# A change to a kernel

A Trainium2 kernel in raw Bass. Each change is traced through the code before it is run; then its result is given, and at the end why.

## The inputs

From the reference program:

~~~python
kernel_name = 'mk_gnn_ffn_d1_gnn_r8_1f9429'
~~~

The reference program's inputs, by name, type and shape:

~~~text
x: float32 [2500, 256]
src: int32 [42500]
dst: int32 [42500]
L0_gnn_Wq: float32 [256, 256]
L0_gnn_bq: float32 [256]
L0_gnn_Wk: float32 [256, 256]
L0_gnn_bk: float32 [256]
L0_gnn_Wv: float32 [256, 256]
L0_gnn_bv: float32 [256]
L0_gnn_Wskip: float32 [256, 256]
L0_gnn_bskip: float32 [256]
L0_gnn_gamma: float32 [256]
L0_gnn_beta_ln: float32 [256]
L0_ffn_W_gat: float32 [256, 16]
L0_ffn_att_src: float32 [4, 4]
L0_ffn_att_dst: float32 [4, 4]
L0_ffn_b_gat: float32 [16]
L0_ffn_ln_gamma: float32 [16]
L0_ffn_ln_beta: float32 [16]
L0_ffn_W1: float32 [4, 256, 512]
L0_ffn_b1: float32 [4, 512]
L0_ffn_W2: float32 [4, 512, 256]
L0_ffn_b2: float32 [4, 256]
L0_ffn_edge_index: int32 [2, 131072]
~~~

## The kernel

This version passes the check below. Parts that the changes do not touch are left out, as marked.

~~~python
from contextlib import ExitStack
import concourse.bass as bass
from concourse import mybir
from concourse.alu_op_type import AluOpType as ALU
F32 = mybir.dt.float32
BF16 = mybir.dt.bfloat16
I32 = mybir.dt.int32
U32 = mybir.dt.uint32
ACT = mybir.ActivationFunctionType
AX_X = mybir.AxisListType.X
ds = bass.ds
N = 2500
# ... lines 13 to 15 left out
T = 125
NT = N // T
SEG = 500
NSEG = N // SEG
TPS = SEG // T
KC = D // 128
NEXP = 4
F = 512
FC = F // 128
LN_EPS = 1e-5
NEG = -1e30
NEG_FLOOR = -1e20
QSCALE = C ** -0.5
W = 2
PA, PB = 125, 128
EA, EB = 42500, 131072
LA, LB = W * PA, W * PB
GPA, GPB = 10, 8
CA, CB = W * GPA, W * GPB
NBA, NBB = EA // (LA * GPA), EB // (LB * GPB)
# ... lines 36 to 41 stand in the diff
SEG_ORDER = [1, 2, 3, 4, 0]
def build(nc, x, src_a, dst_a, Wq, bq, Wk, bk, Wv, bv, Wskip, bskip, gamma, beta, Wgat, att_src, att_dst,
          b_gat, g_gamma, g_beta, W1, b1, W2, b2, edge_index, out):
    ctx = ExitStack()
    with ctx:
        def sb(name, shape, dt=F32):
# ... lines 48 to 55 stand in the diff
        ident = sb("ident", [128, 128])
        ones_row = sb("ones_row", [1, 128])
        spare_a = sb("spare_a", [128, CA])
        spare_b = sb("spare_b", [128, CB])
        order_a = sb("order_a", [128, W, LB], BF16)
        order_b = sb("order_b", [128, W, LB], BF16)
        eps = sb("eps", [128, 1])
        tiny = sb("tiny", [128, 1])
        KA = sb("KA", [128, NBA * CA])
        KB = sb("KB", [128, NBB * CB])
        keyrow_b = sb("keyrow_b", [128, RING_B, GPB * LB])
        weight_a = sb("weight_a", [128, RING_A, CA])
        weight_b = sb("weight_b", [128, RING_B, CB])
        cell_a = sb("cell_a", [128, RING_A, CA], U32)
        cell_b = sb("cell_b", [128, RING_B, CB], U32)
        shift = sb("shift", [128, CA])
        moved = sb("moved", [128, CA])
        X = sb("X", [128, NT, D])
        QK = sb("QK", [128, 2 * KC * N])
        VS = sb("VS", [128, 2 * NT * D])
        qT = QK[:, 0:KC * N].rearrange("p (k n) -> p k n", k=KC)
        kT = QK[:, KC * N:2 * KC * N].rearrange("p (k n) -> p k n", k=KC)
        S_all = QK[:, 0:H * N].rearrange("p (h n) -> p h n", h=H)
# ... lines 79 to 90 left out
        counts = sb("counts", [128, N])
        mask = sb("mask", [128, N], BF16)
        lnc = sb("lnc", [128, N])
        L = [sb(f"L{i}", [128, N]) for i in range(2)]
        PT = sb("PT", [128, 4, SEG])
# ... lines 96 to 121 left out
        wqk = L[0][:, 1024:2048].rearrange("p (w k n) -> p w k n", w=2, k=KC)
        wvs = L[1][:, 1024:2048].rearrange("p (k n) -> p k n", k=KC)
        ints = [L[0][:, 0:1024].bitcast(I32), L[1][:, 0:1024].bitcast(I32)]
        rowkey = [counts[:, 0:1024], lnc[:, 0:1024]]
        rowtmp = [counts[:, 1024:2048], lnc[:, 1024:2048]]
        dummyrow = mask[:, 0:2048].bitcast(F32)
        out_of_range = QK[:, 1024:2048]
        equal = hid[:].rearrange("p a f n -> p (a f n)").bitcast(BF16).rearrange("p (c n) -> p c n", c=4)
        keyrow_a = [counts, lnc]
        spare_rows = keyrow_b[:].rearrange("p s n -> p (s n)")
        LB4 = [L[0], L[1], spare_rows[:, 0:N], spare_rows[:, N:2 * N]]
        zeros = PT[:, :, :].rearrange("p a b -> p (a b)")
        QA = EA // 500
        const_ready = sem("const_ready")
        zeros_ready = sem("zeros_ready")
        ea_loaded = sem("ea_loaded")
        eb_loaded = sem("eb_loaded")
        x_loaded = sem("x_loaded")
        w_loaded = sem("w_loaded")
        zero_a = [sem(f"zero_a{i}") for i in range(2)]
        zero_b = [sem(f"zero_b{i}") for i in range(2)]
        keystep = sem("keystep")
        rowkeys_ready = sem("rowkeys_ready")
        keycols_done = sem("keycols_done")
        keycols_ready = sem("keycols_ready")
        keys_stored_a = sem("keys_stored_a")
        keys_stored_b = sem("keys_stored_b")
        row_a = [sem(f"row_a{j}") for j in range(RING_A)]
        row_b = [sem(f"row_b{j}") for j in range(RING_B)]
        step_a = sem("step_a")
        step_b = sem("step_b")
        cells_a = sem("cells_a")
        cells_b = sem("cells_b")
        landed_a = [sem(f"landed_a{i}") for i in range(2)]
        landed_b = [sem(f"landed_b{i}") for i in range(2)]
        vstep = sem("vstep")
        rs_ready = sem("rs_ready")
        dev_ready = sem("dev_ready")
        xn_ready = sem("xn_ready")
        xn_turned = sem("xn_turned")
# ... lines 162 to 166 left out
        def attention_sems(g):
            names = ["half_loaded", "counts_loaded", "mask_ready", "ln_ready", "lnc_ready", "vs", "qk_done", "masked",
# ... lines 169 to 180 left out
        gvar = sem("gvar")
        gdev = sem("gdev")
        gmax = sem("gmax")
        gexp = sem("gexp")
        gate_ready = sem("gate_ready")
        e_xn = sem("e_xn")
        e_turned = sem("e_turned")
        e_xt = sem("e_xt")
        e_hid = sem("e_hid")
        e_act = sem("e_act")
        e_out = sem("e_out")
        e_step = sem("e_step")
        stored = sem("stored")
        CONSTANTS = 13
        passed = sem("passed")
        def wait_apart(eng, s, value):
# ... lines 197 to 211 stand in the diff
            sp.dma_start(ints[0][0:QA, 512:1012], src_a.rearrange("(q f) -> q f", q=QA)).then_inc(ea_loaded, 16)
            edges_b = edge_index.rearrange("two (q f) -> two q f", q=128)
            sp.dma_start(ints[1][:, :], edges_b[1]).then_inc(eb_loaded, 16)
            sp.dma_start(QK[:, 0:1024].bitcast(I32), edges_b[0]).then_inc(eb_loaded, 16)
            sp.dma_start(X[0:T], x.rearrange("(t p) d -> p t d", p=T)).then_inc(x_loaded, 16)
            def weights(dst, src_ap, slow=False):
                sp.dma_start(dst, src_ap, allow_slow_non_contiguous=slow).then_inc(w_loaded, 16)
            def spread(row, p):
                return row.rearrange("(a n) -> a n", a=1).broadcast_to([p, row.shape[0]])
            weights(wqk[:, 0], Wq.rearrange("(k p) n -> p k n", p=128))
            weights(wqk[:, 1], Wk.rearrange("(k p) n -> p k n", p=128))
            weights(wvs[:, :, 0:D], Wv.rearrange("(k p) n -> p k n", p=128))
            weights(wvs[:, :, D:2 * D], Wskip.rearrange("(k p) n -> p k n", p=128))
            weights(bvs[:, 0:D], bv.rearrange("(a n) -> a n", a=1))
            weights(bvs[:, D:2 * D], bskip.rearrange("(a n) -> a n", a=1))
            weights(bqk[:, 0], bq.rearrange("(k p) -> p k", p=128), True)
            weights(bqk[:, 1], bk.rearrange("(k p) -> p k", p=128), True)
            weights(wg_sb[:], Wgat.rearrange("(k p) n -> p k n", p=128))
            weights(rows_ln[:, 0], spread(gamma, 128))
            weights(rows_ln[:, 1], spread(beta, 128))
            weights(att[:, 0], spread(att_src.rearrange("h e -> (h e)"), 128))
            weights(att[:, 1], spread(att_dst.rearrange("h e -> (h e)"), 128))
            weights(gat_rows[:, 0], spread(b_gat, 128))
            weights(gat_rows[:, 1], spread(g_gamma, 128))
# ... lines 236 to 243 stand in the diff
            sp.dma_start(keys_b.rearrange("(q f) -> q f", q=128), rowkey[1]).then_inc(keys_stored_b, 16)
            def load_rows(keys, batch, dst, P, n, done):
                row = keys[ds(batch * n, n)].rearrange("(a n) -> a n", a=1).broadcast_to([P, n])
                sp.dma_start(dst, row).then_inc(done, 16)
            def rows_a(batch, slot):
                load_rows(keys_a, batch, keyrow_a[slot][0:PA, :], PA, GPA * LA, row_a[slot])
            def rows_b(batch, slot):
                load_rows(keys_b, batch, keyrow_b[:, slot, :], PB, GPB * LB, row_b[slot])
            sp.wait_ge(keys_stored_a, 16)
            sp.wait_ge(keys_stored_b, 16)
            sp.wait_ge(keycols_done, 2)
            for j in range(RING_A):
                rows_a(j, j)
            for j in range(RING_B):
                rows_b(j, j)
            with sp.Fori(1, (NBA - 1) // RING_A) as i:
                for j in range(RING_A):
                    sp.wait_ge(cells_a, RING_A * (i - 1) + j + 1)
                    rows_a(RING_A * i + j, j)
            sp.wait_ge(cells_a, NBA - RING_A)
            rows_a(NBA - 1, 0)
# ... lines 265 to 272 stand in the diff
            load_counts(tables_a, 1, a, 1)
            def tile_a(t, first, last):
                if first:
                    for n in range(B_EARLY - RING_B):
                        sp.wait_ge(cells_b, n + 1)
                        rows_b(RING_B + n, n)
                for j in range(RING_B):
                    n = B_EARLY + RING_B * t + j
                    sp.wait_ge(cells_b, n - RING_B + 1)
                    rows_b(n, (B_EARLY + j) % RING_B)
                    if j == 1 and not first and not last:
                        load_counts(tables_a, t + 1, a, t + 1)
            tile_a(0, True, False)
            with sp.Fori(1, NT - 1) as t:
                tile_a(t, False, False)
            tile_a(NT - 1, False, True)
            sp.wait_ge(landed_b[0], LANDED_B)
            sp.wait_ge(landed_b[1], LANDED_B)
            sp.wait_ge(a["lnc_ready"], NT)
            load_counts(tables_b, 0, b, None)
# ... lines 293 to 296 left out
            sp.dma_start(S_all[0:T], s_rows.rearrange("h t p -> h (t p)").rearrange("(a h) n -> a h n", a=1)
                         .broadcast_to([T, H, N])).then_inc(s_loaded, 16)
# ... lines 299 to 303 left out
            load_counts(tables_b, 1, b, 1)
            with sp.Fori(1, NT - 1) as t:
                load_counts(tables_b, t + 1, b, t + 1)
            with sp.Fori(0, NT) as t:
                sp.wait_ge(e_step, 2 * NEXP * (t + 1))
                sp.dma_start(out[ds(t * T, T), :], y[0:T, :]).then_inc(stored, 16)
            sp.wait_ge(stored, 16 * NT)
        @block.gpsimd
        def _(pool):
            pool.memset(zeros, 0.0).then_inc(zeros_ready, 1)
# ... lines 314 to 320 left out
            pool.iota(spare_a[:].rearrange("p (g c) -> p g c", c=W), pattern=[[0, GPA], [PA, W]], base=DUMMY, channel_multiplier=1,
                      allow_small_or_imprecise_dtypes=True).then_inc(const_ready, 1)
            pool.iota(spare_b[:].rearrange("p (g c) -> p g c", c=W), pattern=[[0, GPB], [PB, W]], base=DUMMY, channel_multiplier=1,
# ... lines 324 to 326 left out
            pool.memset(ones_row[:], 1.0).then_inc(const_ready, 1)
            pool.memset(qz[:], 0.0).then_inc(qz_zeroed, 1)
            pool.wait_ge(const_ready, 10)
            pool.affine_select(out=ident[:], in_=ident[:], compare_op=ALU.not_equal, fill=1.0, base=0,
                               pattern=[[-1, 128]], channel_multiplier=1).then_inc(const_ready, 1)
            for m, P in ((order_a, PA), (order_b, PB)):
                pool.affine_select(out=m[:], in_=m[:], compare_op=ALU.is_ge, fill=EARLIER, base=0,
                                   pattern=[[-P, W], [1, LB]], channel_multiplier=-1).then_inc(const_ready, 1)
            def scatter(tables, P, slot_cells, slot_weights, groups, landed, before):
                for g in range(groups):
                    i = g % len(tables)
                    if before[i] is not None or g >= len(tables):
                        wait_apart(pool, landed[i], 16 * W * (g // len(tables)) + (0 if before[i] is None else before[i]))
                    for c in range(W * g, W * g + W):
                        pool.indirect_dma_start(
# ... lines 342 to 375 stand in the diff
                    pool.wait_ge(landed_a[1], LANDED_A[1])
                    add_counts(tables_a, 0, a)
                scatter_b(n, n % RING_B, n == 0)
            def beside_tile(t, last):
                if not last:
                    add_counts(tables_a, t + 1, a)
                for j in range(RING_B):
                    scatter_b(B_EARLY + RING_B * t + j, (B_EARLY + j) % RING_B)
            with pool.Fori(0, NT - 1) as t:
                beside_tile(t, False)
            beside_tile(NT - 1, True)
            with pool.Fori(0, NT) as t:
                add_counts(tables_b, t, b)
        def turn_and_sum(pe, sems, tiles, v, vpar, h, src_tile, M, first, o_free):
            pe.wait_ge(sems["exp_done"], v + 1)
# ... lines 391 to 415 left out
        def keep_turned(act, sems, v, vpar, first, segs=range(NSEG)):
# ... lines 417 to 428 left out
        def _(pe):
            pe.wait_ge(const_ready, CONSTANTS)
            pe.wait_ge(rowkeys_ready, 1)
            for c in range(4):
                last = pe.transpose(S[0:PA, 0, c * QA:(c + 1) * QA], rowkey[0][0:QA, c * PA:(c + 1) * PA],
# ... lines 434 to 463 left out
            with pe.Fori(1, NT) as t:
# ... lines 465 to 478 left out
                wait_apart(pe, a["o_kept"], H * t + H)
                for h in range(H):
                    last = pe.transpose(S[0:T, 0, h * C:(h + 1) * C], oT[0:C, h, :], ident[0:C, 0:C])
                last.then_inc(a["epi1"], 1)
            def epi2(t):
                pe.wait_ge(a["xn2_ready"], t + 1)
                for k in range(KC):
                    last = pe.transpose(S[:, 0, k * T:(k + 1) * T], xn[0:T, k * 128:(k + 1) * 128],
                                        ident[0:T, 0:T])
                last.then_inc(a["epi2"], 1)
            def epi3(t):
                pe.wait_ge(a["xt2_ready"], t + 1)
                for k in range(KC):
                    last = pe.matmul(S[0:T, 0, 0:16], xt[:, k, :], wg_sb[:, k, :], start=(k == 0), stop=(k == KC - 1))
                last.then_inc(a["epi3"], 1)
# ... lines 494 to 504 stand in the diff
                        epi2(t - 1)
                        lent = (a["xt2_ready"], t)
                    logits(t, h, not (first and h == 0), lent)
                    if not (first and h == 0):
                        v = H * t + h - 1
                        turn_and_sum(pe, a, L, v, h + 3, (h + 3) % 4, values_a, C, first and h == 1,
                                     None if first or (second and h == 0) else v - 3)
                if not first:
                    pe.wait_ge(a["masked"], H * t + H)
                    epi3(t - 1)
            pe.wait_ge(proj_kept, 2 * NT)
            tile_a(0, True, False)
            tile_a(1, False, True)
            with pe.Fori(2, NT) as t:
                tile_a(t, False, False)
# ... lines 520 to 540 left out
            with pe.Fori(1, NT) as t:
# ... lines 542 to 558 left out
                    last.then_inc(e_hid, 1)
                def output(e):
                    pe.wait_ge(e_act, NEXP * t + e + 1)
                    if not (first and e < 2):
                        pe.wait_ge(e_step, 2 * (NEXP * t + e - 2) + 1)
                    for f in range(FC):
                        last = pe.matmul(S[0:T, 3 + e % 2, 0:D], hid[:, e % 2, f, 0:T], w2_sb[:, e, f, :],
                                         start=(f == 0), stop=(f == FC - 1))
                    last.then_inc(e_out, 1)
                hidden(0)
                for e in range(NEXP):
                    if e + 1 < NEXP:
                        hidden(e + 1)
                    output(e)
            experts(0, True)
            with pe.Fori(1, NT) as t:
# ... lines 575 to 580 stand in the diff
            act.wait_ge(keycols_done, 2)
            kb = KB[:].rearrange("p (q c) -> p c q", c=8)
# ... lines 583 to 605 stand in the diff
                               bias=nmr[0:T, ds(t, 1)], scale=rs[0:T, ds(t, 1)]).then_inc(xn_ready, 1)
                act.wait_ge(xn_turned, t + 1)
                if not first:
                    act.wait_ge(proj_done, 2 * t)
                act.activation(xt[:], TP[0][:, 0:KC * T].rearrange("p (k n) -> p k n", k=KC), ACT.Copy).then_inc(xt_ready, 1)
                act.wait_ge(proj_done, 2 * t + 1)
                for w, dst_ap, sc in ((0, qT, 1.0), (1, kT, 1.0)):
                    for m in range(KC):
                        last = act.activation(dst_ap[:, m, ds(t * T, T)], S[:, 3, (w * KC + m) * T:(w * KC + m + 1) * T],
                                              ACT.Identity, bias=bqk[:, w, m:m + 1], scale=sc)
                last.then_inc(proj_kept, 1)
                act.wait_ge(proj_done, 2 * t + 2)
                act.activation(VS[0:T].rearrange("p (w t d) -> p w t d", w=2, t=NT)[:, :, ds(t, 1), :]
                               .rearrange("p w t d -> p w (t d)"),
                               S[0:T, 4, :].rearrange("p (w d) -> p w d", w=2), ACT.Copy).then_inc(proj_kept, 1)
# ... lines 621 to 626 stand in the diff
                    act.wait_ge(a["qk_done"], H * (t - 1) + h + 1)
                act.activation(qz[r:r + C, h, :], qT[r:r + C, h // 2, ds(t * T, T)], ACT.Copy, scale=QSCALE)\
                   .then_inc(a["qz_ready"], 1)
            def keep_sums(v, h, wait):
                act.wait_ge(a["av_done"], NSEG * (v + 1))
                if wait is not None:
                    act.wait_ge(a["epi1"], wait)
                act.activation(oT[0:C, h, :], O[0:C, h * T:(h + 1) * T], ACT.Copy).then_inc(a["o_kept"], 1)
            def logs(sems, t):
                act.wait_ge(sems["mask_ready"], t + 1)
                act.activation(counts[0:T], counts[0:T], ACT.Ln, bias=tiny[0:T]).then_inc(sems["ln_ready"], 1)
            def turn_copy(t):
                act.wait_ge(a["epi2"], t + 1)
                act.activation(xt[:], S[:, 0, 0:KC * T].rearrange("p (k n) -> p k n", k=KC), ACT.Copy)\
                   .then_inc(a["xt2_ready"], 1)
            def gelu_of(t):
                act.wait_ge(a["y_ready"], t + 1)
                act.activation(y[0:T], y[0:T], ACT.Gelu).then_inc(a["gelu_done"], 1)
                for i in range(2):
                    act.wait_ge(a["var_ready"], 2 * t + 1 + i)
                    act.activation(sm[0:T, 2 + 4 * i:3 + 4 * i], sm[0:T, 1 + 4 * i:2 + 4 * i], ACT.Sqrt, bias=eps[0:T])\
                       .then_inc(a["dev_done"], 1)
            def tile_a(t, first, last):
                for h in range(H):
                    if h == 3 and not first:
                        turn_copy(t - 1)
                    if not (first and h == 0):
                        keep_turned(act, a, H * t + h - 1, h + 3, first and h == 1)
                    exps(act, a, L, H * t + h, h)
                    if not (first and h == 0):
                        second = isinstance(t, int) and t == 1 and h == 0
                        keep_sums(H * t + h - 1, (h + 3) % 4,
                                  None if first or second else (t if h else t - 1))
                    if not last:
# ... lines 661 to 667 stand in the diff
            for h in range(H):
                copy_q(0, h, False)
            logs(a, 0)
            tile_a(0, True, False)
            tile_a(1, False, False)
            with act.Fori(2, NT - 1) as t:
                tile_a(t, False, False)
            tile_a(NT - 1, False, True)
            keep_turned(act, a, H * NT - 1, 3, False)
            keep_sums(H * NT - 1, 3, NT - 1)
            gelu_of(NT - 1)
            turn_copy(NT - 1)
            act.wait_ge(s_turned, 1)
            act.activation(sT[0:H * NT, :], S[0:H * NT, 0, 0:T], ACT.Copy).then_inc(s_kept, 1)
            def keep_sums_b(t, first):
                act.wait_ge(b["av_done"], NSEG * H * (t + 1))
# ... lines 684 to 702 left out
            with act.Fori(2, NT - 1) as t:
# ... lines 704 to 725 left out
            with act.Fori(1, NT) as t:
                experts(t, False)
        @block.vector
        def _(v):
# ... lines 730 to 735 left out
            def make_keys(i, dst_i, src_i, P, width):
                key, tmp = rowkey[i][0:P, 0:width], rowtmp[i][0:P, 0:width]
                step(v.tensor_scalar(tmp, dst_i, float(N), None, ALU.min), keystep)
                step(v.tensor_scalar(key, src_i, float(N - 1), None, ALU.min), keystep)
                step(v.scalar_tensor_tensor(key, tmp, float(N), key, ALU.mult, ALU.add), keystep)
                spare = dummyrow[0:P, 0:width]
                outside = out_of_range[0:P, 0:width]
                step(v.tensor_scalar(outside, tmp, float(N), None, ALU.is_ge), keystep)
                step(v.tensor_tensor(tmp, spare, key, ALU.subtract), keystep)
                step(v.tensor_tensor(tmp, tmp, outside, ALU.mult), keystep)
                v.tensor_tensor(key, key, tmp, ALU.add).then_inc(rowkeys_ready, 1)
# ... lines 747 to 751 left out
            def compare(batch, rows, K, order, spare, P, groups, loaded, loaded_by, stepper, cells, weights, done,
# ... lines 753 to 758 left out
                n, width = W * groups, W * P
                for c in range(n):
                    g = c // W
                    if c >= 4:
                        v.wait_ge(stepper, batch * (n + 2) + c - 3)
                    v.scalar_tensor_tensor(equal[0:P, c % 4, 0:width], rows[0:P, g * width:(g + 1) * width],
                                           K[0:P, ds(batch * n + c, 1)], order[0:P, c % W, 0:width],
                                           ALU.is_equal, ALU.mult, accum_out=weights[0:P, c:c + 1])\
                     .then_inc(stepper, 1)
                v.wait_ge(stepper, batch * (n + 2) + n)
                v.tensor_tensor(shift[0:P, 0:n], spare[0:P], K[0:P, ds(batch * n, n)], ALU.subtract).then_inc(stepper, 1)
                v.wait_ge(stepper, batch * (n + 2) + n + 1)
                v.scalar_tensor_tensor(moved[0:P, 0:n], weights[0:P], EARLIER, shift[0:P, 0:n], ALU.is_ge, ALU.mult)\
                 .then_inc(stepper, 1)
                v.wait_ge(stepper, batch * (n + 2) + n + 2)
                v.tensor_tensor(cells[0:P], moved[0:P, 0:n], K[0:P, ds(batch * n, n)], ALU.add).then_inc(done, 1)
            def compare_a(batch, slot, turn, landed, before):
                compare(batch, keyrow_a[slot], KA, order_a, spare_a, PA, GPA, row_a[slot], 16 * (turn + 1), step_a,
                        cell_a[:, slot], weight_a[:, slot], cells_a, landed, before)
# ... lines 778 to 785 stand in the diff
            v.wait_ge(x_loaded, 16)
            for t in range(NT):
                step(v.bn_stats(stats[0:T], X[0:T, t, :]))
                if t < NT - 1:
                    step(v.bn_aggr(mv[0:T, t, :], stats[0:T]))
            v.bn_aggr(mv[0:T, NT - 1, :], stats[0:T]).then_inc(rs_ready, 1)
            v.wait_ge(dev_ready, 1)
            step(v.reciprocal(rs[0:T], rs[0:T]))
            step(v.tensor_tensor(nmr[0:T], mv[0:T, :, 0], rs[0:T], ALU.mult))
            v.tensor_scalar(nmr[0:T], nmr[0:T], -1.0, None, ALU.mult).then_inc(rs_ready, 1)
# ... lines 796 to 807 stand in the diff
            def mask_of(sems, t, first):
                v.wait_ge(sems["counts_loaded"], 32 * (t + 1))
                if not first:
                    v.wait_ge(sems["lnc_ready"], t)
                v.tensor_scalar(mask[0:T], counts[0:T], 0.0, NEG, ALU.is_equal, ALU.mult).then_inc(sems["mask_ready"], 1)
            def lnc_of(sems, t):
                v.wait_ge(sems["ln_ready"], t + 1)
                v.tensor_tensor(lnc[0:T], mask[0:T], counts[0:T], ALU.add).then_inc(sems["lnc_ready"], 1)
            def row_max(sems, u, t, tile_L, h, in0, warm, close_last):
                wait_apart(v, sems["lnc_ready"], t + 1)
                v.tensor_tensor_reduce(out=tile_L[0:T].rearrange("p (s n) -> p s n", s=NSEG), in0=in0,
                                       in1=lnc[0:T].rearrange("p (s n) -> p s n", s=NSEG), scale=1.0, scalar=NEG,
                                       op0=ALU.add, op1=ALU.max, accum_out=mx[0:T, h:h + 1]).then_inc(sems["masked"], 1)
                if close_last:
                    denominators(sems, t - 1)
# ... lines 823 to 828 left out
            def divide_a(t):
                v.wait_ge(a["epi1"], t + 1)
                skip = SK[0:T, ds(t, 1), :].rearrange("p a d -> p (a d)")
                for h in range(H):
                    last = v.scalar_tensor_tensor(y[0:T, h * C:(h + 1) * C], S[0:T, 0, h * C:(h + 1) * C],
                                                  rden[0:T, h:h + 1], skip[:, h * C:(h + 1) * C], ALU.mult, ALU.add)
                last.then_inc(a["y_ready"], 1)
            def finish_a(t):
                n = [0]
                def link(ins):
                    n[0] += 1
                    ins.then_inc(a["vs"], 1)
                    wait_apart(v, a["vs"], LINKS * t + n[0])
                v.wait_ge(a["gelu_done"], t + 1)
                link(v.bn_stats(stats[0:T], y[0:T]))
                v.bn_aggr(sm[0:T, 0:2], stats[0:T]).then_inc(a["var_ready"], 1)
                v.wait_ge(a["dev_done"], 2 * t + 1)
                link(v.reciprocal(sm[0:T, 3:4], sm[0:T, 2:3]))
                link(v.tensor_scalar(z[0:T], y[0:T], sm[0:T, 0:1], sm[0:T, 3:4], ALU.subtract, ALU.mult))
                link(v.tensor_tensor(z[0:T], z[0:T], rows_ln[0:T, 0], ALU.mult))
                link(v.tensor_tensor(z[0:T], z[0:T], rows_ln[0:T, 1], ALU.add))
                xrow = X[0:T, ds(t, 1), :].rearrange("p a d -> p (a d)")
                link(v.tensor_tensor(xrow, z[0:T], xrow, ALU.add))
                link(v.bn_stats(stats[0:T], xrow))
                v.bn_aggr(sm[0:T, 4:6], stats[0:T]).then_inc(a["var_ready"], 1)
                v.wait_ge(a["dev_done"], 2 * t + 2)
                link(v.reciprocal(sm[0:T, 7:8], sm[0:T, 6:7]))
                v.tensor_copy(rs[0:T, ds(t, 1)], sm[0:T, 7:8])
                v.tensor_copy(mv[0:T, ds(t, 1), 0:1].rearrange("p a b -> p (a b)"), sm[0:T, 4:5])
                v.tensor_scalar(xn[0:T], xrow, sm[0:T, 4:5], sm[0:T, 7:8], ALU.subtract, ALU.mult)\
                 .then_inc(a["xn2_ready"], 1)
                assert n[0] == LINKS
            def keep_h(t):
                v.wait_ge(a["epi3"], t + 1)
                hrow = HV[0:T, ds(t, 1), :].rearrange("p a d -> p (a d)")
                v.tensor_copy(hrow, S[0:T, 0, 0:16])
                for i in range(2):
                    last = v.tensor_tensor(prod[0:T, i], S[0:T, 0, 0:16], att[0:T, i], ALU.mult)
                last.then_inc(b["x2_ready"], 1)
                v.wait_ge(b["x2_ready"], t + 1)
                v.tensor_reduce(s_all[0:T, :, ds(t, 1)].rearrange("p h a -> p (h a)"),
                                prod[0:T, 0].rearrange("p (h e) -> p h e", h=H), AX_X, ALU.add)
                v.tensor_reduce(t_all[0:T, ds(t, 1), :].rearrange("p a h -> p (a h)"),
                                prod[0:T, 1].rearrange("p (h e) -> p h e", h=H), AX_X, ALU.add).then_inc(a["h_kept"], 1)
            def denominators(sems, t):
                v.wait_ge(sems["exp_done"], H * t + H)
                v.tensor_scalar(rden[0:T], den[0:T], 1e-16, None, ALU.add).then_inc(sems["summed"], 1)
                v.wait_ge(sems["summed"], 2 * t + 1)
                v.reciprocal(rden[0:T], rden[0:T]).then_inc(sems["summed"], 1)
                v.wait_ge(sems["summed"], 2 * t + 2)
            PLACES = {0: 0, 1: 1, 2: None, 3: 2}
# ... lines 880 to 886 stand in the diff
                        v.wait_ge(a["turned"], NSEG * (u - 1))
# ... lines 888 to 895 stand in the diff
                    if first and h == 0:
                        for n in range(RING_B, B_EARLY):
                            compare_late(n, n - RING_B, 1)
                    j = PLACES[h]
# ... lines 900 to 905 stand in the diff
            lnc_of(a, 0)
            tile_a(0, True, False)
            with v.Fori(1, NT - 1) as t:
                tile_a(t, False, False)
            tile_a(NT - 1, False, True)
            denominators(a, NT - 1)
            divide_a(NT - 1)
            finish_a(NT - 1)
            keep_h(NT - 1)
            def diagonal(t):
                v.wait_ge(b["counts_loaded"], 32 * (t + 1))
                block_t = counts[0:T, ds(t * T, T)]
                v.tensor_tensor(block_t, block_t, ident[0:T, 0:T], ALU.add).then_inc(b["y_ready"], 1)
                v.wait_ge(b["y_ready"], t + 1)
            def read_sums(t):
                v.wait_ge(b["epi1"], t + 1)
                for h in range(H):
                    last = v.tensor_scalar(agg[0:T, ds(t, 1), h * NEXP:(h + 1) * NEXP].rearrange("p a e -> p (a e)"),
                                           S[0:T, 1, h * NEXP:(h + 1) * NEXP], rden[0:T, h:h + 1], None, ALU.mult)
                last.then_inc(b["agg_read"], 1)
            def tile_b(t, first, last):
                for h in range(H):
# ... lines 928 to 931 left out
                    v.tensor_scalar(e, S_all[0:T, h, :], t_all[0:T, ds(t, 1), h:h + 1].rearrange("p a b -> p (a b)"),
                                    None, ALU.add).then_inc(b["vs"], 1)
# ... lines 934 to 950 left out
            with v.Fori(1, NT - 1) as t:
# ... lines 952 to 956 left out
            def over_tiles(row16):
                return row16.rearrange("p (a n) -> p a n", a=1).broadcast_to([T, NT, 16])
            def over_cols(col, n):
                return col.rearrange("p (t a) -> p t a", a=1).broadcast_to([T, NT, n])
# ... lines 961 to 963 left out
            step(v.tensor_tensor(G, G, over_tiles(gat_rows[0:T, 0]), ALU.add), gstep)
            step(v.tensor_reduce(mean, G, AX_X, ALU.add), gstep)
# ... lines 966 to 969 left out
            step(v.tensor_reduce(var, big, AX_X, ALU.add), gstep)
# ... lines 971 to 975 left out
            step(v.tensor_tensor(G, G, over_tiles(gat_rows[0:T, 2]), ALU.add), gstep)
            score = L[0][0:T, 700:700 + NT * NEXP].rearrange("p (t e) -> p t e", t=NT)
            step(v.tensor_reduce(score, G.rearrange("p t (h e) -> p t e h", h=H), AX_X, ALU.add), gstep)
# ... lines 979 to 982 left out
            for e in range(NEXP):
                other = score[:, :, e:e + 1]
                step(v.tensor_tensor(beats, other.broadcast_to([T, NT, NEXP]), score, ALU.is_gt), gstep)
                step(v.tensor_tensor(rank, rank, beats, ALU.add), gstep)
                if e + 1 < NEXP:
                    n_after = NEXP - e - 1
                    step(v.tensor_tensor(beats[:, :, 0:n_after], other.broadcast_to([T, NT, n_after]),
                                         score[:, :, e + 1:], ALU.is_equal), gstep)
                    step(v.tensor_tensor(rank[:, :, e + 1:], rank[:, :, e + 1:], beats[:, :, 0:n_after], ALU.add), gstep)
# ... lines 992 to 997 left out
            step(v.tensor_reduce(best, gate[0:T], AX_X, ALU.add), gstep)
            step(v.reciprocal(best, best), gstep)
            step(v.tensor_tensor(gate[0:T], gate[0:T], over_cols(best, NEXP), ALU.mult), gstep)
            def norm_again(t):
                xrow = X[0:T, ds(t, 1), :].rearrange("p a d -> p (a d)")
                v.tensor_scalar(xn[0:T], xrow, mv[0:T, ds(t, 1), 0:1].rearrange("p a b -> p (a b)"),
                                rs[0:T, ds(t, 1)], ALU.subtract, ALU.mult).then_inc(e_xn, 1)
            def experts(t, first, last):
                xrow = X[0:T, ds(t, 1), :].rearrange("p a d -> p (a d)")
                for e in range(NEXP):
# ... lines 1008 to 1016 left out
                    v.tensor_tensor(z[0:T], S[0:T, 3 + e % 2, 0:D], b2_sb[0:T, e], ALU.add).then_inc(e_step, 1)
                    v.wait_ge(e_step, n + 1)
                    v.scalar_tensor_tensor(y[0:T], z[0:T], gate[0:T, ds(t, 1), e:e + 1].rearrange("p a b -> p (a b)"),
                                           xrow if e == 0 else y[0:T], ALU.mult, ALU.add).then_inc(e_step, 1)
            norm_again(0)
            experts(0, True, False)
            with v.Fori(1, NT - 1) as t:
# ... lines 1024 to 1029 left out
def kernel(**inputs):
# ... lines 1031 to 1035 left out
    for name in _ORDER:
        arr = np.ascontiguousarray(inputs[name])
        arrays[f"in_{name}"] = arr
        args.append(nc.dram_tensor(f"in_{name}", arr.shape, mybir.dt.from_np(arr.dtype), kind="ExternalInput").ap())
    out = nc.dram_tensor("out_0", (N, D), F32, kind="ExternalOutput").ap()
# ... lines 1041 to 1043 left out
~~~

## The check

Each version is built for the chip and then run in the instruction-level simulator with its race detector on. The run must end, and the outputs must be finite and agree with the reference within bounds. A version can fail by a data race, a semaphore race, a deadlock, NaN or inf, wrong values, a read of memory that it has not written, or a refusal by the build. The simulator fills memory that was never written with NaN and refuses most reads of bytes that still belong to an earlier tile.

## Change 1, to the kernel above

~~~diff
--- before.py
+++ after.py
@@ -36,6 +36,10 @@
 EARLIER = 4096.0
 DUMMY = N * N
 ROWS = N + 1
+SLICES = 20
+SLICE = -(-ROWS * N // (SLICES * 256))
+CELLS = SLICES * 256 * SLICE
+FULL = T // 16 * 16
 RING_A, RING_B = 2, 3
 B_EARLY = NBB - RING_B * NT
 assert NBA % RING_A == 1 and RING_B <= B_EARLY <= RING_B + 1
@@ -48,8 +52,8 @@
             return ctx.enter_context(nc.sbuf_tensor(name, shape, dt))
         def sem(name):
             return ctx.enter_context(nc.semaphore(name))
-        tables_a = [nc.dram_tensor(f"table_a{i}", [ROWS * N, 1], F32).ap() for i in range(2)]
-        tables_b = [nc.dram_tensor(f"table_b{i}", [ROWS * N, 1], F32).ap() for i in range(2)]
+        tables_a = [nc.dram_tensor(f"table_a{i}", [CELLS, 1], F32).ap() for i in range(2)]
+        tables_b = [nc.dram_tensor(f"table_b{i}", [CELLS, 1], F32).ap() for i in range(2)]
         keys_a = nc.dram_tensor("keys_a", [EA], F32).ap()
         keys_b = nc.dram_tensor("keys_b", [EB], F32).ap()
         s_rows = nc.dram_tensor("s_rows", [H, NT, T], F32).ap()
@@ -197,15 +201,14 @@
             eng.wait_ge(s, value)
             if not isinstance(value, int):
                 eng.sem_inc(passed, 1)
-        def clear(eng, table, done):
-            eng.dma_start(table[0:N * N, :].rearrange("(p r n) o -> p r (n o)", p=T, n=2000),
-                          zeros[0:T, 0:2000].rearrange("p (o n) -> p o n", o=1)
-                          .broadcast_to([T, N * N // T // 2000, 2000])).then_inc(done, 16)
-            eng.dma_start(table[N * N:N * ROWS, :].rearrange("(p n) o -> p (n o)", p=T),
-                          zeros[0:T, 0:N // T]).then_inc(done, 16)
-        LANDED_A = [16 * W * (GPA + (NBA - 1) * GPA // 2), 16 * W * (NBA - 1) * GPA // 2]
-        ZEROS_B = NT + 1
-        LANDED_B = 16 * W * NBB * GPB // 2
+        def clear(eng, table, t, done):
+            eng.dma_start(table[ds(t * 256 * SLICE, 256 * SLICE), :].rearrange("(p r n) o -> p r (n o)", p=128, r=2),
+                          zeros[:, 0:SLICE].rearrange("p (o n) -> p o n", o=1).broadcast_to([128, 2, SLICE]))\
+               .then_inc(done, 16)
+        A_HALF, B_HALF = 16 * W * GPA // 2, 16 * W * GPB // 2
+        A_FIRST = 4 * A_HALF
+        LANDED_A = [A_FIRST + (NBA - 2) * A_HALF, (NBA - 2) * A_HALF]
+        LANDED_B = NBB * B_HALF
         @block.sync
         def _(sp):
             sp.dma_start(ints[0][0:QA, 0:500], dst_a.rearrange("(q f) -> q f", q=QA)).then_inc(ea_loaded, 16)
@@ -236,8 +239,6 @@
             weights(gat_rows[:, 2], spread(g_beta, 128))
             for e in range(NEXP):
                 weights(b1_sb[:, e], b1[e].rearrange("(k p) -> p k", p=128), True)
-            sp.wait_ge(zeros_ready, 1)
-            clear(sp, tables_a[0], zero_a[0])
             sp.wait_ge(rowkeys_ready, 1)
             sp.dma_start(keys_a.rearrange("(q f) -> q f", q=QA), rowkey[0][0:QA, 0:500]).then_inc(keys_stored_a, 16)
             sp.wait_ge(rowkeys_ready, 2)
@@ -265,8 +266,9 @@
             def load_counts(tables, t, sems, built):
                 if built is not None:
                     sp.wait_ge(sems["lnc_ready"], built)
-                sp.dma_start(counts[0:T, :], tables[0][ds(t * T * N, T * N), :].rearrange("(p n) o -> p (n o)", p=T))\
-                  .then_inc(sems["half_loaded"], 16)
+                for p0, p1 in ((0, FULL), (FULL, T)):
+                    sp.dma_start(counts[p0:p1, :], tables[0][ds(t * T * N + p0 * N, (p1 - p0) * N), :]
+                                 .rearrange("(p n) o -> p (n o)", n=N)).then_inc(sems["half_loaded"], 16)
             sp.wait_ge(landed_a[0], LANDED_A[0])
             sp.wait_ge(landed_a[1], LANDED_A[1])
             load_counts(tables_a, 0, a, None)
@@ -342,34 +344,32 @@
                             tables[i], bass.IndirectOffsetOnAxis(ap=slot_cells[0:P, c:c + 1], axis=0),
                             slot_weights[0:P, c:c + 1], None, bounds_check=ROWS * N - 1, oob_is_err=True,
                             compute_op=ALU.add).then_inc(landed[i], 16)
-            HALF_A, HALF_B = 16 * W * GPA // 2, 16 * W * GPB // 2
             def scatter_a(batch, slot, fresh):
                 wait_apart(pool, cells_a, batch + 1)
-                done = (batch - 1) * HALF_A
+                done = (batch - 2) * A_HALF
                 scatter(tables_a, PA, cell_a[:, slot], weight_a[:, slot], GPA, landed_a,
-                        [done + 2 * HALF_A, None if fresh else done])
+                        [A_FIRST + done, None if fresh else done])
             def scatter_b(batch, slot, fresh=False):
                 wait_apart(pool, cells_b, batch + 1)
                 scatter(tables_b, PB, cell_b[:, slot], weight_b[:, slot], GPB, landed_b,
-                        [None, None] if fresh else [batch * HALF_B] * 2)
+                        [None, None] if fresh else [batch * B_HALF] * 2)
             def add_counts(tables, t, sems):
-                wait_apart(pool, sems["half_loaded"], 16 * (t + 1))
-                for n in range(2):
-                    pool.dma_start(counts[0:T, n * N // 2:(n + 1) * N // 2],
-                                   tables[1][ds(t * T * N, T * N), :].rearrange("(p n) o -> p (n o)", p=T)
-                                   [:, n * N // 2:(n + 1) * N // 2],
-                                   accum_op=ALU.add).then_inc(sems["counts_loaded"], 16)
-            pool.wait_ge(zero_a[0], 32)
-            wait_apart(pool, cells_a, 1)
-            scatter(tables_a[0:1], PA, cell_a[:, 0], weight_a[:, 0], GPA, landed_a[0:1], [None])
-            pool.wait_ge(zero_a[1], 32)
-            for j in range(RING_A):
-                scatter_a(1 + j, (1 + j) % RING_A, j == 0)
-            with pool.Fori(1, (NBA - 1) // RING_A) as i:
+                wait_apart(pool, sems["half_loaded"], 32 * (t + 1))
+                rows = tables[1][ds(t * T * N, T * N), :].rearrange("(p n) o -> p (n o)", p=T)
+                for n0, n1 in ((0, N // 2), (N // 2, N)):
+                    pool.dma_start(counts[0:T, n0:n1], rows[:, n0:n1], accum_op=ALU.add).then_inc(sems["counts_loaded"], 16)
+            pool.wait_ge(zero_a[0], 16 * SLICES)
+            for n in range(2):
+                wait_apart(pool, cells_a, n + 1)
+                scatter(tables_a[0:1], PA, cell_a[:, n], weight_a[:, n], GPA, landed_a[0:1],
+                        [n * 2 * A_HALF if n else None])
+            pool.wait_ge(zero_a[1], 16 * SLICES)
+            scatter_a(2, 0, True)
+            with pool.Fori(2, (NBA + 1) // RING_A) as i:
                 for j in range(RING_A):
-                    scatter_a(RING_A * i + 1 + j, (1 + j) % RING_A, False)
+                    scatter_a(RING_A * i - 1 + j, (1 + j) % RING_A, False)
             for i in range(2):
-                pool.wait_ge(zero_b[i], 16 * ZEROS_B)
+                pool.wait_ge(zero_b[i], 16 * SLICES)
             for n in range(B_EARLY):
                 if n == 1:
                     pool.wait_ge(landed_a[0], LANDED_A[0])
@@ -494,11 +494,11 @@
             def tile_a(t, first, second):
                 for h in range(H):
                     lent = None
-                    if h >= 2 and not first:
+                    if h in (1, 3) and not first:
                         pe.wait_ge(a["masked"], H * t + h)
                     if h == 0 and not first and not second:
                         lent = (a["h_kept"], t - 1)
-                    if h == 2 and not first:
+                    if h == 1 and not first:
                         epi1(t - 1)
                         lent = (a["y_ready"], t)
                     if h == 3 and not first:
@@ -575,6 +575,13 @@
                 experts(t, False)
         @block.scalar
         def _(act):
+            def clear_paced(table, done, slices):
+                for t in slices:
+                    if t >= 2:
+                        act.wait_ge(done, 16 * (t - 1))
+                    clear(act, table, t, done)
+            act.wait_ge(zeros_ready, 1)
+            clear_paced(tables_a[0], zero_a[0], range(0, 6))
             act.wait_ge(keycols_done, 1)
             act.activation(KA[0:PA].rearrange("p (q c) -> p c q", c=4),
                            S[0:PA, 0, 0:4 * QA].rearrange("p (c q) -> p c q", c=4), ACT.Copy).then_inc(keycols_ready, 1)
@@ -583,23 +590,15 @@
             for i in range(2):
                 act.activation(kb[:, 4 * i:4 * i + 4, :], S[:, 1 + i, :].rearrange("p (c q) -> p c q", c=4),
                                ACT.Copy).then_inc(keycols_ready, 1)
-            act.wait_ge(zero_a[0], 32)
-            clear(act, tables_a[1], zero_a[1])
-            def clear_slice(t):
-                for i in range(2):
-                    act.dma_start(tables_b[i][ds(t * T * N, T * N), :].rearrange("(p r n) o -> p r (n o)", p=T, r=2),
-                                  zeros[0:T, 0:N // 2].rearrange("p (o n) -> p o n", o=1)
-                                  .broadcast_to([T, 2, N // 2])).then_inc(zero_b[i], 16)
-            for i in range(2):
-                act.dma_start(tables_b[i][N * N:N * ROWS, :].rearrange("(p n) o -> p (n o)", p=T),
-                              zeros[0:T, 0:N // T]).then_inc(zero_b[i], 16)
+            clear_paced(tables_a[0], zero_a[0], range(6, SLICES))
+            clear_paced(tables_a[1], zero_a[1], range(0, SLICES))
             act.wait_ge(const_ready, CONSTANTS)
             act.wait_ge(rs_ready, 1)
             act.activation(rs[0:T], mv[0:T, :, 1], ACT.Sqrt, bias=eps[0:T]).then_inc(dev_ready, 1)
             act.wait_ge(rs_ready, 2)
             act.wait_ge(w_loaded, 16 * 20)
             def project(t, first):
-                clear_slice(t)
+                clear(act, tables_b[0], t, zero_b[0])
                 if not first:
                     act.wait_ge(xn_turned, t)
                 act.activation(xn[0:T], X[0:T, ds(t, 1), :].rearrange("p a d -> p (a d)"), ACT.Identity,
@@ -621,6 +620,7 @@
             project(0, True)
             with act.Fori(1, NT) as t:
                 project(t, False)
+            clear_paced(tables_b[1], zero_b[1], range(0, SLICES))
             def copy_q(t, h, wait):
                 r = (h % 2) * C
                 if wait:
@@ -661,7 +661,7 @@
                         copy_q(t + 1, h, True)
                     if h == 2 and not last:
                         logs(a, t + 1)
-                    if h == 2 and not first:
+                    if h == 1 and not first:
                         gelu_of(t - 1)
             act.wait_ge(qz_zeroed, 1)
             act.wait_ge(proj_kept, 2 * NT)
@@ -778,8 +778,6 @@
             def compare_b(batch, slot, turn, landed, before):
                 compare(batch, keyrow_b[:, slot], KB, order_b, spare_b, PB, GPB, row_b[slot], 16 * (turn + 1), step_b,
                         cell_b[:, slot], weight_b[:, slot], cells_b, landed, before)
-            A_FIRST = 16 * W * GPA
-            A_HALF, B_HALF = A_FIRST // 2, 16 * W * GPB // 2
             v.wait_ge(keycols_ready, 3)
             compare_a(0, 0, 0, [], [])
             compare_a(1, 1, 0, [], [(cells_a, 1)])
@@ -796,12 +794,14 @@
             compare_b(0, 0, 0, [], [(cells_a, 2)])
             compare_b(1, 1, 0, [], [(cells_b, 1)])
             compare_b(2, 2, 0, [], [(cells_b, 2)])
-            compare_a(2, 0, 1, [(landed_a[0], A_FIRST)], [(cells_b, 3)])
+            compare_a(2, 0, 1, [(landed_a[0], 2 * A_HALF)], [(cells_b, 3)])
+            compare_a(3, 1, 1, [(landed_a[0], A_FIRST)], [(cells_a, 3)])
             def sent_a(batch):
-                return [(landed_a[0], A_FIRST + (batch - 2) * A_HALF), (landed_a[1], (batch - 2) * A_HALF)]
-            with v.Fori(1, (NBA - 1) // RING_A) as i:
-                compare_a(RING_A * i + 1, 1, i, sent_a(RING_A * i + 1), [(cells_a, RING_A * i + 1)])
-                compare_a(RING_A * i + 2, 0, i + 1, sent_a(RING_A * i + 2), [(cells_a, RING_A * i + 2)])
+                return [(landed_a[0], A_FIRST + (batch - 3) * A_HALF), (landed_a[1], (batch - 3) * A_HALF)]
+            with v.Fori(2, NBA // RING_A) as i:
+                for j in range(RING_A):
+                    compare_a(RING_A * i + j, j, i, sent_a(RING_A * i + j), [(cells_a, RING_A * i + j)])
+            compare_a(NBA - 1, 0, NBA // RING_A, sent_a(NBA - 1), [(cells_a, NBA - 1)])
             def compare_late(batch, slot, turn):
                 sent = (batch - RING_B + 1) * B_HALF
                 compare_b(batch, slot, turn, [(landed_b[0], sent), (landed_b[1], sent)], [(cells_b, batch)])
@@ -880,7 +880,7 @@
             def tile_a(t, first, last):
                 for h in range(H):
                     u = H * t + h
-                    if h == 2 and not first:
+                    if h == 1 and not first:
                         divide_a(t - 1)
                     v.wait_ge(a["qk_done"], u + 1)
                     if not (first and h < 2):
@@ -888,8 +888,6 @@
                     row_max(a, u, t, L[h % 2], h, S[0:T, :, 0:SEG], not first, h == 0 and not first)
                     if h == 2 and not last:
                         mask_of(a, t + 1, False)
-                    if h == 2 and not first:
-                        finish_a(t - 1)
                     if h == 3 and not last:
                         v.wait_ge(a["masked"], u + 1)
                         lnc_of(a, t + 1)
@@ -900,6 +898,8 @@
                     if j is not None:
                         n = B_EARLY + j
                         compare_late(RING_B * t + n, n % RING_B, t + n // RING_B)
+                    if h == 1 and not first:
+                        finish_a(t - 1)
                 if not first:
                     keep_h(t - 1)
             mask_of(a, 0, True)
~~~

### Trace

1. Hunks in order.
- Constants SLICES, SLICE, CELLS and FULL are added.
- tables_a and tables_b grow to CELLS.
- clear becomes a slice of 256*SLICE cells. LANDED_A and LANDED_B are rewritten.
- The SP clear of tables_a[0] and its zeros_ready wait are removed.
- load_counts is split into two DMAs on half_loaded.
- Pool: batches 0 and 1 go to tables_a[0], the loop is shifted, and the zero waits become 16*SLICES.
- PE: epi1 moves from h==2 to h==1.
- ACT: clear_paced is added, the projection clears tables_b[0], tables_b[1] is cleared afterwards, and gelu_of moves to h==1.
- DVE: the compare_a schedule changes, and divide_a and finish_a move to h==1.

2. Clear shapes. ROWS*N = 6,252,500. Divided by 5120 and rounded up, SLICE = 1222 and CELLS = 6,256,640. A slice is 312,832 cells = 128*2*1222. Slice 19 ends at 20*312,832 = 6,256,640, exactly CELLS. `zeros[:, 0:SLICE]` takes 1222 of PT's 2000 columns on 128 partitions. `pool.memset(zeros, 0.0)` fills all of them, and ACT waits `zeros_ready` before the first clear. A zero-step source with a DRAM destination whose elements are each named once is legal. The indirect bound ROWS*N-1 stays inside the table.

3. Are all cells cleared before scatters? tables_a[0] gets slices 0..5 and then 6..19, 320 on zero_a[0]. tables_a[1] gets 320. tables_b[0] gets one slice per project(t), t = 0..19, 320. tables_b[1] gets 320. The Pool waits are all `16 * SLICES` = 320, the full total, so each wait needs every clear on that semaphore.

4. Pacing waits. `if t >= 2: act.wait_ge(done, 16 * (t - 1))`: at t=2 the wait is for 16 with clears 0 and 1 possibly in flight, at t=6 for 80, at t=19 for 288. Can increments of two clears mix? The Trainium skill's DMA page says intermediate values may mix engines' completions of two DMAs, so 16 does not prove slice 0 landed. What depends on it? Only the issue of slice t, which touches other cells and reads zeros. No buffer is reused, and the sole consumer waits for 320. No data rests on the ambiguity. The clears share one issuing queue and one shape. Whether the detector objects to a wait whose increments may mix, even where nothing relies on it, is not settled by the printed lines. This remains the open risk.

5. Is zeros (PT) overwritten while a clear reads it? The attention's turned copies write PT. They follow exps, which follow row_max, lnc and mask_of(a, 0), which waits counts_loaded. Pool issues add_counts only after both `zero_b` waits, so all 80 clears have ended. Closed by `pool.wait_ge(zero_b[i], 16 * SLICES)`.

6. Pool counts. W=2, GPA=10, A_HALF=160, A_FIRST=640, NBA=17. Batch 0 on landed_a[0]: group g waits 32g and the batch ends at 320. Batch 1 has before 320, so g=0 waits 320 and the batch ends at 640. Batch 2: before is [640, None], ending at 800 and 160. The loop i = 2..8 runs batches 2i-1 and 2i: 3 with slot 1, 4 with slot 0, up to 15 and 16. Batch 3: done=160, before [800, 160], matching. The end is 640+15*160 = 3040 and 2400, equal to LANDED_A.

7. DVE counts. Batch 2 overwrites slot 0 after landed_a[0] >= 320. Pool itself waits 320 before batch 1, so only batch 0's increments meet it. Batch 3 waits 640, which Pool also waits before batch 2. The loop i = 2..7 covers batches 4..15. sent_a(4) = [800, 160], which is batch 2 landed. Batch 16 is slot 0, turn 8, needing row_a[0] >= 144. SP loads slot 0 for batches 0,2,...,16, nine loads, 144. sent_a(16) = [2720, 2240], and batch 14 lands at 640+13*160 = 2720 and 13*160 = 2080. That disagrees by 160 on the second semaphore.

8. Recomputing the second entry of step 7: `(batch - 3) * A_HALF` for 16 is 13*160 = 2080, so both entries match. The 2240 was an arithmetic slip.

9. Start order. ACT clears six slices, then waits keycols_done. The paced waits need only DMAs already issued. DVE waits dev_ready after compares 0 and 1, whose own waits name no clear. compare_a(2) needs Pool's batch 0, which needs zero_a[0], issued before ACT's dev work. The removed SP wait guarded only the removed clear. No cycle.

10. load_counts. FULL=112, with rows 0..111 and 112..124. The offsets `t*T*N + p0*N` and lengths (p1-p0)*N agree, and partition 112 is fine for a DMA. half_loaded gains 32 per tile and Pool waits 32*(t+1). The next load waits lnc_ready, so no later increment mixes. Each accumulate waits for both halves, and its two column halves are disjoint.

11. PE epilogue, tile t, h=1. `pe.wait_ge(a["masked"], H * t + h)` waits 4t+1, so the h=0 row maximum has left S. epi1(t-1) waits o_kept 4t. ACT's keep_sums(4t-1) runs at its h=0 after exps(4t), whose inputs come from h=0 alone. The av_done it needs comes from PE's turn_and_sum at h=0. Available. For t=1 the same holds with o_kept 4.

12. Does logits(t,1) overwrite bank 0 while divide_a reads it? lent is (y_ready, t), and DVE calls divide_a(t-1) before waiting for qk_done 4t+2, so there is neither race nor cycle. The denominators were made in row_max at h=0. At h=2 the explicit wait is gone. No epilogue transpose stands there now, and h=1 relied on logits alone before. The body of logits is left out.

13. ACT h=1: keep_turned(4t), exps(4t+1), keep_sums(4t, wait epi1 >= t), copy_q, then gelu_of(t-1). DVE: divide_a, row_max(h=1), compare_late, finish_a(t-1) waiting gelu_done t. PE after logits(t,1) does turn_and_sum(4t), which releases ACT. ACT never needs row_max(h=2) before gelu_of, so finish_a cannot block it. logs(t+1) comes later, at h=2, after mask_of.

14. Buffers moved earlier. finish_a(t-1) writes xn. Its previous reader, epi2(t-2), precedes PE's logits of tile t, which DVE has waited on. y's previous reads in finish_a(t-2) are closed by link waits. PE's epi2(t-1) at h=3 waits xn2_ready t, and epi3 at the tile's end still waits xt2_ready. The oT rows for head 0 are held by epi1 >= t in keep_sums.

15. Weighing. Counts, coverage and the moved epilogue close by hand. The riskiest new access is the clears' read of PT, closed by the zero_b totals ahead of counts_loaded. The only remaining danger is a semaphore report on the paced waits of step 4, which no data depends on. The forecast is a pass, with that doubt left standing.

Verdict before the run: it passes the check (chance of passing: 66 in 100).

### Result

The version failed with a semaphore race.

~~~text
SemaphoreRace: Activation (I-2962) waits for semaphore $106 zero_a0 >= 16, which can be met by Activation (I-2959) (incremented it to 16) and also by Activation (I-2960) (incremented it to 32): on hardware the wait may pass after either.
~~~

## Trying a fix

Step 4 found it: at t=2 the wait is `zero_a0 >= 16`, while clears I-2959 and I-2960 are unordered and raise it to 16 and 32. With one semaphore per table, the wait must count every clear already issued on it; the shared `clear_paced` also serves zero_a1 and zero_b1. Waiting on pairs keeps two in flight.

~~~diff
--- before.py
+++ after.py
@@ -578,6 +578,6 @@
             def clear_paced(table, done, slices):
                 for t in slices:
-                    if t >= 2:
-                        act.wait_ge(done, 16 * (t - 1))
+                    if t >= 2 and t % 2 == 0:
+                        act.wait_ge(done, 16 * t)
                     clear(act, table, t, done)
             act.wait_ge(zeros_ready, 1)
~~~

At even t the wait counts all t clears issued so far, and clear t is issued only after it, so no uncounted increment can meet it. Slice 6 waits for 96, issued in the first range, so the split is safe. Totals stay 320, and no wait asks for a clear not yet issued. The remaining risk is a fault hidden behind this one, mainly in the moved epilogue and the left-out body of logits. Chance of passing: 80 in 100.

The patched version passed the check.

The run confirms that waiting for every clear issued so far, at each even t, removes the race; the patched version was not run on a chip. The patch cures the fault with one semaphore per table. It gives up the rolling overlap: slice t may no longer be issued while slice t - 1 is in flight when t is even. The shared helper covers `zero_a[1]` and `zero_b[1]` too, and `project` has no paced wait to mend.

## Why change 1 failed

The rule that decides the case: an increment that a wait does not count is safe when it is ordered after that wait, or after the increments that the wait counted; here clear 1's increment is ordered after neither, and it can meet the wait in place of clear 0's. The Trainium skill's DMA page gives the ground for DMAs: engines finish independently, so two DMAs in flight on one semaphore can reach 16 between them before either has fully landed.

Before the change, the printed waits on the clears' semaphores asked for the full total, such as `act.wait_ge(zero_a[0], 32)` over the two clears of a table.

On a chip the early pass would only issue a slice sooner. Slices are disjoint, `zeros` is only read, and Pool waited for the full 320, so no data is harmed by this wait (not run).

The trace in hindsight. Step 4 went wrong. It found that at t = 2 "the wait is for 16 with clears 0 and 1 possibly in flight", then held that the detector's view "is not settled by the printed lines". It assumed that an ambiguous wait with no dependent data might be accepted.

The check lists a semaphore race as a failure of its own, beside a data race, and the message states no condition that data rest on the wait. The remark that the clears share one queue and one shape closes nothing: nothing is ordered across the engines over which a clear may be spread, so one engine's increment for clear 1 can fill the count while another engine's for clear 0 is still missing.

Step 15 repeated the error by ranking this as a leftover doubt under a pass. The 2240 in step 7 was already corrected in step 8. The full-total waits in step 3 and the LANDED_A sums in step 6 recount correctly and stand unchanged in the patched version.

To carry over. When a change paces DMAs by waits on a shared semaphore, list for each wait the increments that it does not count. The wait is a semaphore race, even if no data depends on it, unless each of them is ordered after the wait or after the increments that it counted. Where one engine issues all the DMAs and nothing orders those in flight, a wait for everything issued so far meets the rule.
